# A change to a kernel

A Trainium2 kernel in raw Bass. Each change is traced through the code before it is run; then its result is given, and at the end why.

## The inputs

From the reference program:

~~~python
kernel_name = 'mk_gnn_ffn_d1_gnn_r16_6a6ccc'
~~~

The reference program's inputs, by name, type and shape:

~~~text
x: float32 [3125, 768]
src: int32 [50000]
dst: int32 [50000]
L0_gnn_W0: float32 [768, 768]
L0_gnn_al0: float32 [12, 64]
L0_gnn_ar0: float32 [12, 64]
L0_gnn_b0: float32 [768]
L0_gnn_W1: float32 [768, 768]
L0_gnn_al1: float32 [12, 64]
L0_gnn_ar1: float32 [12, 64]
L0_gnn_b1: float32 [768]
L0_gnn_W2: float32 [768, 768]
L0_gnn_al2: float32 [1, 768]
L0_gnn_ar2: float32 [1, 768]
L0_gnn_b2: float32 [768]
L0_ffn_Wr: float32 [8, 768]
L0_ffn_Wi: float32 [8, 192, 768]
L0_ffn_bi: float32 [8, 192]
L0_ffn_Wo: float32 [8, 768, 192]
L0_ffn_bo: float32 [8, 768]
~~~

## The kernel

This version passes the check below. Parts that the changes do not touch are left out, as marked.

~~~python
# ... lines 1 to 3 stand in the diff
F32 = mybir.dt.float32
F32R = mybir.dt.float32r
BF16 = mybir.dt.bfloat16
I32 = mybir.dt.int32
U32 = mybir.dt.uint32
U8 = mybir.dt.uint8
ALU = mybir.AluOpType
ACT = mybir.ActivationFunctionType
AX_X = mybir.AxisListType.X
P = 128
N, D = 3125, 768
NE = 50000
NB = -(-N // P)
NPAD = NB * P
LAST = N - (NB - 1) * P
KC = D // P
ET = -(-NE // P)
HEADS = (12, 12, 1)
HMAX = max(HEADS)
G = 5
# ... lines 24 to 35 stand in the diff
HALF = D // 2
SPLIT = ((2, 7, 10, 12, 17), (2, 7, 10, 12, 17), (1, 4, 7, 11, 14, 17))
RING = 6
EX, FF = 8, 192
F = EX * FF
# ... lines 41 to 47 stand in the diff
K_ORDER = (1, 2, 3, 4, 5, 0)
NO_NODE = -1.0
SLOPE = 0.2
EPS = 1e-5
class Chain:
    def __init__(self, eng, sem):
        self.eng, self.sem, self.base, self.turns = eng, sem, 0, 0
    def link(self, instruction):
        self.mark(instruction)
        self.follow()
    def mark(self, instruction):
        instruction.then_inc(self.sem, 1)
        self.base += 1
    def follow(self):
        self.eng.wait_ge(self.sem, self.base + self.turns)
    def enter(self, turn, per):
        self.start, self.per, self.turns = self.base, per, turn * per
    def leave(self, trips):
        assert self.base - self.start == self.per, (self.base - self.start, self.per)
        self.turns, self.base = 0, self.start + trips * self.per
class Block:
    def __init__(self, c, i=None):
# ... lines 70 to 73 left out
        self.rows = LAST if i is None and c == NB - 1 else P
# ... lines 75 to 77 left out
def gnn_ffn(nc, x, edges, gnn, ffn, out):
    with ExitStack() as ctx:
# ... lines 80 to 83 left out
        table = [nc.dram_tensor(f"table{l}", (NPAD, PITCH), F32, kind="Internal").ap()
                 for l, h in enumerate(HEADS)]
# ... lines 86 to 88 left out
        PS = ctx.enter_context(nc.psum_tensor("PS", [P, 8, 512], F32))
        with nc.sbuf_tensor("arena_h", [P, 2 * IN_ARENA * G * SLOT], BF16) as arena_h:
            pass
        arena = sb("arena", [P, IN_ARENA * G * SLOT])
        with nc.sbuf_tensor("W_rest_r", [P, 3, KC, D + 2 * HMAX], F32R) as W_rest_r:
            pass
        W = sb("W", [P, 3, KC, D + 2 * HMAX])
        with nc.sbuf_tensor("parts", [P, RING, 2, ROW], F32R) as parts:
            with nc.sbuf_tensor("S_weighted", [P, NBUF, G, P], F32) as S_weighted:
# ... lines 98 to 100 left out
        with nc.sbuf_tensor("xT_rest", [P, 2, D], F32R) as xT_rest:
            with nc.sbuf_tensor("local_rows", [P, 4 * P], BF16) as local_rows:
                below = EX * 2 * 2 * HALF - KC * (D + 2 * HMAX) - 2 * D - 2 * P
                with nc.sbuf_tensor("below_W", [P, below], F32) as below_W:
                    with nc.sbuf_tensor("W_lead", [P, KC, D + 2 * HMAX], F32R) as W_lead:
                        pass
        WoT = sb("WoT", [P, EX, 2, 2, HALF])
        WrT = sb("WrT", [P, KC * EX])
        bias = sb("bias", [P, D])
        last_bias = sb("last_bias", [P, D])
        flat_W = W[:, :, :, :].rearrange("p l k n -> p (l k n)")
        W_REST = 3 * KC * (D + 2 * HMAX) - KC * F
        W_rest = flat_W[:, 0:W_REST]
        WiT = flat_W[:, W_REST:].rearrange("p (k f) -> p k f", k=KC)
# ... lines 115 to 128 left out
        src_k = sb("src_k", [P, V], I32)
        dst_k = sb("dst_k", [P, V])
        b_k = sb("b_k", [1, V + 1], I32)
        b_g = sb("b_g", [1, NG, 4], U8)
        b_of = sb("b_of", [1, NG + ER_LEAD, 8], U8)
        ends = sb("ends", [1, NB], I32)
        turns = sb("turns", [1, NS], U8)
        erm = sb("erm", [P, NB, 2 * HMAX])
        ert = sb("ert", [P, NB, HMAX])
        erp = sb("erp", [P, NB * 3 * 2 * HMAX], BF16)
        gm = sb("gm", [P, HMAX])
        gmb = sb("gmb", [P, 2, HMAX])
        with nc.sbuf_tensor("place_first", [P, TOP, EARLY, P], BF16) as place_first:
            pass
        S = sb("S", [P, NBUF, G, P], F32R)
        with nc.sbuf_tensor("local_b", [P, NBUF, G * P], U8) as local_b:
            with nc.sbuf_tensor("ST_b", [P, NBUF, G * P], BF16) as ST_b:
                pass
        ST = sb("ST", [P, NBUF, G, P])
# ... lines 148 to 150 left out
        wt = sb("wt", [P, NBUF, G, HMAX])
        wu = sb("wu", [P, G, 2 * HMAX])
        shift = sb("shift", [P, 1])
# ... lines 154 to 157 left out
        den = sb("den", [P, NB, HMAX])
        stats = sb("stats", [P, 2, 16])
        gate = sb("gate", [P, 96])
        def rows_buf(j, q, width=D):
            return arena[:, (2 * j + q) * D:(2 * j + q) * D + width]
        def zr(q, width):
            return arena[:, 12 * D + q * (D + 2 * HMAX):12 * D + q * (D + 2 * HMAX) + width]
# ... lines 165 to 181 left out
        s_leading = sem("s_leading"); s_rest = sem("s_rest"); s_ones = sem("s_ones")
        s_tick = sem("s_tick")
        s_z = [sem(f"s_z{j}") for j in range(U)]
        s_dl = sem("s_dl"); s_local = sem("s_local"); s_lb = [sem(f"s_lb{j}") for j in range(NBUF // 2)]
        s_S = sem("s_S"); s_apart = sem("s_apart"); s_ST = sem("s_ST"); s_er = sem("s_er"); s_pre = sem("s_pre")
        s_exp = sem("s_exp"); s_msg = sem("s_msg"); s_agg = sem("s_agg"); s_acc_free = sem("s_acc_free")
# ... lines 188 to 201 left out
        AHEAD = U
        def sweep_nodes(eng, stages, chain=None, per=0, count=NB, rolled=True, start=0):
            def steps(i, ts):
# ... lines 205 to 208 left out
            if not rolled:
                steps(None, range(-max(lead for _, lead in stages), count - min(lead for _, lead in stages)))
                return
            steps(None, range(start - max(lead for _, lead in stages), 2))
            trips = (count - 4) // 2
            with eng.Fori(1, 1 + trips) as i:
                if chain:
                    chain.enter(i - 1, per)
                steps(i, (0, 1))
            if chain:
                chain.leave(trips)
            steps(None, range(2 + 2 * trips, count - min(lead for _, lead in stages)))
# ... lines 221 to 227 left out
        def z_width(l):
            return D + 2 * HEADS[l]
        def flat_banks(b):
            return PS[:, b:b + 2, :].rearrange("p b n -> p (b n)")
        def sum_width(l):
            return D + max(HEADS[l], 2)
        def table_width(l):
# ... lines 235 to 251 stand in the diff
            return group_bank(jj)[:, 0:G * 2 * HEADS[l]].rearrange("p (g h) -> p g h", g=G)
        def columns(jj):
            return group_bank(jj)[:, P:2 * P]
        def weights_of(l, jj):
# ... lines 256 to 264 stand in the diff
            return prep(0, V)
        def bk_f():
            return prep(V, V)
        def entered():
# ... lines 269 to 273 left out
        def tiles_below():
            return gate[:, 56:56 + NB - 1]
        def ert_flat(l):
            return ert[:, :, :].rearrange("p b h -> p (b h)")[:, 0:NB * HEADS[l]]
# ... lines 278 to 284 stand in the diff
            of_buffer = range(b % LN_IN, b + 1, LN_IN)
            return s_ln_in[b % LN_IN], 16 * sum(2 if n < NB - HELD else 1 for n in of_buffer)
        def ln_kept(b):
            return ln_buf(LN_IN + b % LN_ADD)
# ... lines 289 to 301 left out
        sizes |= dict.fromkeys(("place", "slot", "whole", "whole_i", "gates", "low_gates"), TOP * NB)
        sizes |= dict.fromkeys(("rising", "slots", "last_slot", "first_slot", "slots_i", "base"), EX)
        sizes |= dict.fromkeys(("expert", "number", "row", "spare", "spare_number"), NS)
        sizes |= {"not_above": EX * EX, "ended": NS * EX, "real": 2, "own_number": 2}
        def routing(name):
            at = F
            for n, size in sizes.items():
                if n == name:
                    return W_rest[:, at:at + size]
                at += size
# ... lines 312 to 317 left out
        def numbers():
            at = 8 * D + TOP * NB * NS
            return arena_h[:, at:at + 2 * TOP * NB * NS].rearrange("p (w j b s) -> p w j b s", w=2, j=TOP, b=NB)
        def at_gate():
            at = 8 * D + 3 * TOP * NB * NS
            return arena_h[:, at:at + 3 * TOP * NB * NS].rearrange("p (w j b s) -> p w j b s", w=3, j=TOP, b=NB)
# ... lines 324 to 329 left out
        def expert_buf(at, size):
            at += 4 * D + TOP * NB * NS // 2
            return arena[:, at:at + size]
# ... lines 333 to 336 left out
        def token_rows(n):
            return arena[:, n % AHEAD_X * D:(n % AHEAD_X + 1) * D]
# ... lines 339 to 344 left out
        def erm_flat(l):
            return erm[:, :, :].rearrange("p b h -> p (b h)")[:, 0:NB * 2 * HEADS[l]]
        block = ctx.enter_context(nc.Block())
        @block.sync
        def _(sp):
# ... lines 350 to 354 left out
            for l, h in enumerate(HEADS):
                used = D + (2 * h if h > 1 else h)
                sp.dma_start(table[l][0:N, used:PITCH], x[:, used - D:PITCH - D]).then_inc(s_filled, 16)
                sp.dma_start(table[l][N:NPAD, used:PITCH], x[0:NPAD - N, used - D:PITCH - D]).then_inc(s_filled, 16)
            def load(l):
                def begin(b):
                    free_again(sp, b, s_in_used, l)
                    ins = []
                    if l == 0:
                        ins.append((in0(b.q)[0:b.rows], x[bass.ds(b.row0(), b.rows), :]))
                    if l:
                        ins.append((in0(b.q), mixed[l - 1][bass.ds(b.row0(), P), :]))
                        ins.append((in1(b.q), table[l - 1][bass.ds(b.row0(), P), 0:D]))
# ... lines 368 to 370 left out
            def copy_x(b):
                sp.dma_start(out[bass.ds(b.row0(), b.rows), :], x[bass.ds(b.row0(), b.rows), :]).then_inc(s_base, 16)
            for l in range(3):
                if l:
                    sp.wait_ge(s_agg, V * l + AHEAD - 2 * G)
# ... lines 376 to 391 left out
                for g in range(0, NG, 2):
                    groups = min(2, NG - g)
# ... lines 394 to 397 left out
                    sp.dma_start(local_b[:, jj:jj + groups, :].rearrange("p g e -> p (g e)"),
                                 local[g * G:(g + groups) * G, :].rearrange("g e -> (g e)").partition_broadcast(P)
                                 ).then_inc(s_lb[jj // 2], 16)
# ... lines 401 to 413 left out
            sp.wait_ge(s_agg, V * 3 + AHEAD - 2 * G)
            for b in range(early):
                load_sums(b)
            sp.wait_ge(s_agg, V * 3 + AHEAD - G)
            for b in range(early):
                load_kept(b)
            for b in range(early, NB):
                load_kept(b)
                if b < NB - HELD:
# ... lines 423 to 434 left out
        def _(pool):
# ... lines 436 to 453 left out
            tki = gate[:, 0:4].bitcast(U32)
            pool.wait_ge(s_tki, 2)
            pool.sem_inc(s_tick)
            for c in range(4):
                n = min(P, V - c * P)
                nc.gpsimd.indirect_dma_start(ek[0:n, c * 2 * P:(c + 1) * 2 * P], None, edges[:, :],
                                             bass.IndirectOffsetOnAxis(tki[0:n, c:c + 1], 0)).then_inc(s_rows_k, 16)
            def store(l):
                def run(b):
                    pool.wait_ge(s_zr, b.n + (NB * l + 1))
                    if HEADS[l] > 1:
                        pool.wait_ge(s_tab, b.n + (NB * l + 1))
                    pool.sem_inc(s_tick)
                    nc.gpsimd.dma_start(table[l][bass.ds(b.row0(), P), 0:table_width(l)],
                                        zr(b.q, table_width(l))).then_inc(s_stored[b.q], 16)
                    if l == 1:
                        nc.gpsimd.dma_start(out[bass.ds(b.row0(), P), :], last_bias[:, :], accum_op=ALU.add).then_inc(s_bias_added, 16)
                    if l == 2:
                        nc.gpsimd.dma_start(out[bass.ds(b.row0(), P), :], zr(b.q, D), accum_op=ALU.add).then_inc(s_x_kept[b.q], 16)
# ... lines 473 to 477 left out
            def gather_tokens(n):
                if n >= AHEAD_X:
                    pool.wait_ge(s_xgTp, n - AHEAD_X + 1)
                nc.gpsimd.indirect_dma_start(token_rows(n), None, normed[:, :], bass.IndirectOffsetOnAxis(
                    token_of[:, n:n + 1].bitcast(U32), 0)).then_inc(s_xg[n % AHEAD_X], 16)
            def add_to_tokens(n):
# ... lines 484 to 490 left out
                elif n:
                    pool.wait_ge(s_added[(n + 1) % 2], 16)
                pool.sem_inc(s_tick)
                nc.gpsimd.indirect_dma_start(out[:, :], bass.IndirectOffsetOnAxis(
                    target_of[:, n:n + 1].bitcast(U32), 0), zr(n % 2, D), None, compute_op=ALU.add).then_inc(s_added[n % 2], 16)
            for l in range(3):
# ... lines 497 to 503 left out
                pool.wait_ge(s_stored[0], 16 * (NB // 2 + 1) * (l + 1))
                pool.wait_ge(s_stored[1], 16 * (NB // 2) * (l + 1))
                pool.wait_ge(s_tab, NB * (l + 1))
                pool.wait_ge(s_tables, 1)
# ... lines 508 to 520 stand in the diff
                pool.wait_ge(*ln_stored(s_kept, b, LN_OUT))
            pool.wait_ge(s_routed, 1)
            for n in range(AHEAD_X):
                gather_tokens(n)
            pool.wait_ge(s_gates, 1)
# ... lines 526 to 530 left out
        def _(act):
            ac = Chain(act, s_acts)
            def load_weights(l):
                act.dma_start(W[:, l, :, 0:D], gnn[l]["W"].rearrange("(k p) n -> p k n", p=P)).then_inc(s_w[l], 16)
# ... lines 535 to 554 left out
            def make_finish(l):
                def finish_rows(b):
                    if l == 0:
                        std(b, 0)
                    else:
                        act.wait_ge(s_stat, b.n + (NB * l + 1))
                        ac.link(nc.scalar.activation(in1(b.q), in1(b.q), ACT.Exp))
                        nc.scalar.activation(in1(b.q), in1(b.q), ACT.Identity, bias=eps[:, 1:2]).then_inc(s_std, 1)
                return finish_rows
            def lead_of_W(l, ks):
                if l:
                    act.wait_ge(s_waug, KC + l)
                for k in ks:
                    if l == 0:
                        act.wait_ge(s_waug, k + 1)
                    nc.scalar.activation(W_lead[:, k, 0:z_width(l)], W[:, l, k, 0:z_width(l)], ACT.Copy).then_inc(s_W_lead, 1)
            def node_sweep(l):
# ... lines 572 to 582 left out
                if l == 0:
                    lead_of_W(0, range(KC))
                else:
                    lead_of_W(l, K_ORDER[-1:])
                    finish_rows(Block(1))
                stages = [(xt, 1), (finish_rows, 2), (copy_z, 0)]
# ... lines 589 to 606 stand in the diff
                            weight = row[:, D:D + 1]
                            nc.scalar.activation(parts[:, n, 0, D:D + 2], weight.broadcast_to([P, 2]), ACT.Copy)
                            nc.scalar.activation(parts[:, n, 0, 0:D], row[:, 0:D], ACT.Copy,
                                                 scale=weight).then_inc(s_leading, 1)
                def close_blocks(g):
                    lo, hi = nc.values_load_multi_w_load_instructions(
                        b_g[0:1, bass.ds(g, 1), 0:2].rearrange("o g j -> o (g j)"),
                        engines=[mybir.EngineType.Activation], min_val=0, max_val=NB,
                        skip_runtime_bounds_check_because="b(k) is a sum of NB - 1 comparisons")[1]
                    with act.If(lo < hi):
                        with act.Fori(lo, hi) as b:
                            close(b)
                def close(b):
                    end = act.value_load(ends[0:1, bass.ds(b, 1)], min_val=0, max_val=V)
                    odd = (b + l) % 2
                    at = flat_PS[:, bass.ds(odd * 1024, 1024)].rearrange("p (c n) -> p c n", c=2)
                    total = HALF + max(H, 2)
                    act.wait_ge(s_agg, end + (V * l + AHEAD))
                    act.sem_inc(s_tick_act)
                    nc.scalar.activation(den[:, :, :].rearrange("p b h -> p (b h)")[:, bass.ds(b * H, H)],
                                         at[:, 1, total - H:total], ACT.Copy).then_inc(s_den, 1)
                    act.wait_ge(s_sums_st, b * 16 + 16 * (NB * l + 1))
                    act.sem_inc(s_tick_act)
                    home = held_sums(b) if l == 2 else sums[:, :]
                    nc.scalar.activation(home.rearrange("p (c n) -> p c n", c=2), at[:, :, 0:HALF], ACT.Copy).then_inc(s_sums, 1)
                    act.wait_ge(s_sums, b + (NB * l + 1))
                    act.wait_ge(s_den, b + (NB * l + 1))
                    act.sem_inc(s_tick_act)
# ... lines 635 to 645 stand in the diff
                        act.wait_ge(s_S, g + NG * l)
                    for j in range(G):
                        o = nc.scalar.activation(apart[:, j, :], iota_row[:, :], ACT.Abs, scale=-1.0,
                                                 bias=dst_k[:, bass.ds(g * G + j, 1)])
                    o.then_inc(s_apart, 1)
                    act.wait_ge(s_apart, g + (NG * sum(h > 1 for h in HEADS[:l]) + 1))
# ... lines 652 to 676 stand in the diff
                if l < 2:
                    act.wait_ge(s_agg, V * (l + 1) + AHEAD)
            for l in range(3):
                node_sweep(l)
                edge_sweep(l)
# ... lines 682 to 716 left out
            nc.scalar.activation(routing("e"), routing("d"), ACT.Exp).then_inc(s_e, 1)
# ... lines 718 to 731 left out
        def _(pe):
            pe.sem_inc(s_agg, AHEAD)
# ... lines 734 to 742 left out
            for c in range(4):
                n = min(P, V - c * P)
                last = nc.tensor.matmul(PS[0:n, 1, c:c + 1], entered()[:, c * P:c * P + n], ones[0:NB - 1, 0:1],
                                        start=True, stop=True)
            last.then_inc(s_tk, 1)
            pe.wait_ge(s_rows_f, 1)
            for j in range(2):
                for c in range(4):
                    n = min(P, V - c * P)
                    last = nc.tensor.transpose(PS[:, 2 + j, c * P:c * P + n],
                                               rows_f()[0:n, (2 * c + j) * P:(2 * c + j + 1) * P], ident[0:n, 0:n])
            last.then_inc(s_turned, 1)
            def turn_rows(l, banks):
                def turn(b):
# ... lines 757 to 760 left out
                    for k in range(KC):
# ... lines 762 to 765 left out
            def node_sweep(l):
                def product(b, ks):
                    for k in ks:
                        if b.fixed and b.n == 0 and k == K_ORDER[-1]:
                            pe.wait_ge(s_W_rest, KC * (l + 1))
                        rows = [x[:, k * P:(k + 1) * P] for x in (xT_lead(b.q), xT_rest[:, b.q, :])]
                        W_parts = W_lead[:, k, 0:z_width(l)], W_low(l, k)
                        for x_part, W_part in ((0, 0), (0, 1), (1, 0)):
                            start, stop = k == K_ORDER[0] and x_part == W_part, k == K_ORDER[-1] and x_part == 1
                            nc.tensor.matmul(PS[:, 4 + 2 * b.q, :], rows[x_part], W_parts[W_part][:, 0:512],
                                             start=start, stop=stop)
                            o = nc.tensor.matmul(PS[:, 5 + 2 * b.q, 0:z_width(l) - 512], rows[x_part],
                                                 W_parts[W_part][:, 512:z_width(l)], start=start, stop=stop)
                    return o
                def first_half(b):
                    pe.wait_ge(s_xT_rest, b.n + (NB * l + 1))
                    free_again(pe, b, s_zr, l)
                    product(b, K_ORDER[:KC // 2])
                def second_half(b):
                    product(b, K_ORDER[KC // 2:]).then_inc(s_zp, 1)
                pe.wait_ge(s_W_rest, KC * (l + 1) - (1 if l else 0))
# ... lines 787 to 789 left out
                H = HEADS[l]
# ... lines 791 to 795 left out
            def edge_sweep(l):
                H = HEADS[l]
                for bank in range(4):
                    nc.tensor.matmul(PS[:, bank, :], zeros_h[:, 0:P], zeros_h[:, :], start=True, stop=True)
                def blocks_of(g):
                    return nc.values_load_multi_w_load_instructions(
                        b_of[0:1, bass.ds(g, 1), 0:G].rearrange("o i j -> o (i j)"), engines=[mybir.EngineType.PE],
                        min_val=0, max_val=NB - 1,
                        skip_runtime_bounds_check_because="b(k) is a sum of NB - 1 comparisons")[1]
                def er_of_edges(g, jj, j, b):
                    if j == 0:
                        pe.wait_ge(s_ST, g + (NG * l + 1))
                    for part in range(3):
                        o = nc.tensor.matmul(er_of(l, jj)[:, j, :], ST_b[:, jj, j * P:(j + 1) * P],
                                             erp[:, bass.ds(b * (6 * H) + part * 2 * H, 2 * H)],
# ... lines 811 to 829 stand in the diff
                    for c, n in ((0, HALF), (1, sum_width(l) - HALF)):
                        for row in rows:
                            o = nc.tensor.matmul(flat[:, bass.ds(odd * 1024 + 512 * c, n)], onehot,
# ... lines 833 to 845 stand in the diff
                                for n in ((0, 1), (2, 3, 4))[j // 2]:
                                    er_of_edges(g + ER_LEAD, (jj + ER_LEAD) % NBUF, n, later[n])
                pe.wait_ge(s_erm, l + 1)
                for g in range(ER_LEAD):
# ... lines 850 to 858 stand in the diff
            def turn(b):
                pe.wait_ge(s_turnable, b + 1)
                if b >= 2:
                    pe.wait_ge(s_xT, NB * 3 + b - 1)
                for k in range(KC):
# ... lines 864 to 866 left out
            def logits(b):
                pe.wait_ge(s_xT, NB * 3 + b + 1)
                for k in range(KC):
                    o = nc.tensor.matmul(ln_banks(b)[0:EX, 7 * P:8 * P], WrT[:, k * EX:(k + 1) * EX], ln_xT(b)[:, k * P:(k + 1) * P],
                                         start=(k == 0), stop=(k == KC - 1))
# ... lines 872 to 915 left out
            def turn_tokens(b):
# ... lines 917 to 919 left out
                for k in range(KC):
# ... lines 921 to 923 left out
            def up(b):
                if b.q == 0:
                    experts[:] = nc.values_load_multi_w_load_instructions(
                        expert_at[0:1, bass.ds(b.turn, 1), 0:3].rearrange("o s j -> o (s j)"),
                        engines=[mybir.EngineType.PE], min_val=0, max_val=EX - 1,
                        skip_runtime_bounds_check_because="a sum of EX comparisons, limited to EX - 1")[1]
# ... lines 930 to 934 left out
                for k in range(KC):
                    o = nc.tensor.matmul(to, token_xT(b.q)[:, k * P:(k + 1) * P], WiT[:, k, bass.ds(e * FF, FF)],
                                         start=(k == 0), stop=(k == KC - 1))
                o.then_inc(s_up, 1)
            def down(b):
# ... lines 940 to 943 left out
                for c in range(2):
                    for j, rows in ((0, FH), (1, FH + 1)):
                        o = nc.tensor.matmul(PS[:, 4 + 2 * b.q + c, 0:HALF], hT(b.q)[0:rows, j * P:(j + 1) * P],
                                             flat[0:rows, bass.ds(e * (2 * D) + (2 * c + j) * HALF, HALF)],
# ... lines 948 to 964 left out
        def _(dve):
            dc = Chain(dve, s_dve)
            link = dc.link
            dve.wait_ge(s_const, 12)
            def augment(l, k, j):
                H = HEADS[l]
# ... lines 971 to 980 left out
            enter, enter_at, visit = gate[:, 8:8 + NB - 1], gate[0:NB - 1, 80:81], gate[:, 84:88]
# ... lines 982 to 1007 left out
            nc.vector.tensor_scalar(gate[:, 0:3].bitcast(U32), tile[:, 0:3], float(ET - 1), None, ALU.min).then_inc(s_tki, 1)
            nc.vector.tensor_scalar(gate[0:tail, 3:4].bitcast(U32), tile[0:tail, 3:4], float(ET - 1), None, ALU.min).then_inc(s_tki, 1)
# ... lines 1010 to 1056 left out
            def in_ready(b, l):
                per = (1, 2, 2)[l]
                uses = NB // 2 + 1 - b.q
                dve.wait_ge(s_in[b.q], 16 * per * b.turn + 16 * (per + uses * sum((1, 2, 2)[:l])))
# ... lines 1061 to 1066 left out
            def normalise(b, rows, k):
# ... lines 1068 to 1070 left out
                link(nc.vector.tensor_scalar(xr(b.q), rows, st[:, 12:13], st[:, 15:16], ALU.subtract, ALU.mult))
            def den_flat(l):
                return den[:, :, :].rearrange("p b h -> p (b h)")[:, 0:NB * HEADS[l]]
            def denominators(l, first=0, last=NB):
                some = den_flat(l)[:, first * HEADS[l]:last * HEADS[l]]
                dve.wait_ge(s_den, NB * l + last)
                link(nc.vector.tensor_scalar(some, some, 1.0e-37, None, ALU.max))
                link(nc.vector.reciprocal(some, some))
            def divided(b, u, l):
                H = HEADS[l]
                u = u.rearrange("p (h d) -> p h d", h=H)
                return nc.vector.tensor_tensor(
                    u, u, den_flat(l)[:, bass.ds(b.n * H, H)].unsqueeze(2).broadcast_to([P, H, D // H]), ALU.mult)
            def rest_of_W(l, ks, done):
                for n, k in enumerate(ks):
                    dve.wait_ge(s_W_lead, KC * l + done + n + 1)
                    nc.vector.tensor_tensor(W_low(l, k), W[:, l, k, 0:z_width(l)], f32(W_lead[:, k, 0:z_width(l)]),
                                            ALU.subtract).then_inc(s_W_rest, 1)
            def node_sweep(l):
                H = HEADS[l]
# ... lines 1091 to 1111 left out
                def end(b):
                    dve.wait_ge(s_zr, b.n + (NB * l + 1))
                    el, er = zr(b.q, D + H)[:, D:D + H], zr(b.q, D + 2 * H)[:, D + H:D + 2 * H]
                    nc.vector.tensor_copy(ert_flat(l)[:, bass.ds(b.n * H, H)], er)
                    link(nc.vector.tensor_tensor(gm[0:b.rows, 0:H], gm[0:b.rows, 0:H], el[0:b.rows], ALU.max))
                    if H > 1:
                        link(nc.vector.tensor_scalar(er, el, SLOPE, None, ALU.mult))
# ... lines 1119 to 1123 left out
                if l == 0:
                    rest_of_W(0, range(KC), 0)
                    tables()
                else:
                    dve.wait_ge(s_bias, 16 * l)
                    denominators(l - 1, 0, 2)
                    first, second = Block(0), Block(1)
                    begin(first)
                    begin(second)
                    dve.wait_ge(s_agg, V * l + AHEAD - G)
                    finish(first)
                    dve.wait_ge(s_xTp, NB * l + 1)
                    nc.vector.tensor_copy(xT_lead(0), turned_banks(l, 0)[:, 0:D]).then_inc(s_xT, 1)
                    rest_of_rows(first)
                    rest_of_W(l, K_ORDER[-1:], KC - 1)
# ... lines 1139 to 1144 left out
                else:
                    stages = [(finish, 1), (end, -1), (begin, 2), (rest_of_rows, 1)]
                    sweep_nodes(dve, stages, dc, 2 * (4 + (2 if H > 1 else 1)), start=2)
# ... lines 1148 to 1155 left out
                first, second = e3[:, :, 0:H], e3[:, :, H:2 * H]
                if H > 1:
                    link(nc.vector.tensor_reduce(shift[:, :], PS[:, 7, P:P + H], AX_X, ALU.max))
                    link(nc.vector.tensor_scalar(shift[:, :], shift[:, :], 0.0, None, ALU.max))
                    link(nc.vector.tensor_tensor(first, ert3, highest, ALU.add))
                    link(nc.vector.scalar_tensor_tensor(out=first, in0=first, scalar=SLOPE, in1=first, op0=ALU.mult, op1=ALU.max))
                    link(nc.vector.tensor_scalar(first, first, -1.0, shift[:, 0:1], ALU.mult, ALU.add))
                    link(nc.vector.scalar_tensor_tensor(out=second, in0=ert3, scalar=SLOPE, in1=first, op0=ALU.mult, op1=ALU.add))
                    link(nc.vector.tensor_tensor(first, ert3, first, ALU.add))
                else:
                    link(nc.vector.tensor_copy(first, ert3))
                    link(nc.vector.tensor_tensor(ert3, ert3, highest, ALU.add))
                    link(nc.vector.scalar_tensor_tensor(out=second, in0=ert3, scalar=SLOPE, in1=ert3, op0=ALU.mult, op1=ALU.max))
                part = [erp[:, 0:NB * 6 * H].rearrange("p (b j h) -> p b j h", b=NB, j=3)[:, :, j, :] for j in range(3)]
                link(nc.vector.tensor_copy(part[0], e3))
                link(nc.vector.tensor_tensor(e3, e3, part[0], ALU.subtract))
                link(nc.vector.tensor_copy(part[1], e3))
# ... lines 1173 to 1190 stand in the diff
                    def less_bound():
                        dc.follow()
                        dc.mark(nc.vector.tensor_tensor(u, u, er[:, :, H:2 * H], ALU.subtract))
                    def limit():
                        dc.follow()
# ... lines 1196 to 1204 stand in the diff
                        nc.vector.tensor_tensor(t, u, wu[:, :, H:2 * H], ALU.max).then_inc(s_pre, 1)
# ... lines 1206 to 1214 stand in the diff
                        nc.vector.tensor_tensor(z, z, a, ALU.mult).then_inc(s_msg, 1)
# ... lines 1216 to 1230 stand in the diff
                    else:
                        weight = row[:, D:D + 1]
# ... lines 1233 to 1265 stand in the diff
                    for q in range(2):
                        dve.wait_ge(s_stored[q], 16 * (NB // 2 + 1 - q) * (l + 1))
# ... lines 1268 to 1288 stand in the diff
            def bound(b):
                st = stats[:, b % 2, :]
                dve.wait_ge(s_std, NB + 2 * NB + b + 1)
                link(nc.vector.reciprocal(st[:, 15:16], st[:, 14:15]))
                nc.vector.scalar_tensor_tensor(out=st[:, 14:15], in0=st[:, 12:13], scalar=-1.0, in1=st[:, 15:16],
                                               op0=ALU.mult, op1=ALU.mult).then_inc(s_bound, 1)
            def summed(b):
                u = ln_sum(b)
                dve.wait_ge(*ln_loaded(b))
                if b >= NB - HELD:
# ... lines 1299 to 1325 left out
            def choose(b0, b1, choices):
# ... lines 1327 to 1350 left out
                if b1 == NB:
                    last = one[:, :, n - 1, :]
                    link(ts(last, last, real, None, ALU.mult))
# ... lines 1354 to 1372 left out
            def places_in_slots(b0, b1):
# ... lines 1374 to 1385 left out
                if b1 == NB:
                    last = place[:, :, b1 - b0 - 1:b1 - b0]
                    link(ts(last, last, real, -1.0, ALU.add, ALU.add))
# ... lines 1389 to 1412 left out
            slots, last_slot, first_slot = routing("slots"), routing("last_slot"), routing("first_slot")
# ... lines 1414 to 1432 left out
            for j in range(TOP):
                tt(at_slot()[:, j], iota_row[:, 0:NS].unsqueeze(1).broadcast_to(shape),
                   by_choice("slot")[:, j].unsqueeze(2).broadcast_to(shape), ALU.is_equal).then_inc(s_slotted, 1)
# ... lines 1436 to 1441 left out
            number, row = routing("number"), routing("row")
# ... lines 1443 to 1459 left out
            tt(target_of[:, :], row, spare, ALU.add).then_inc(s_gates, 1)
# ... lines 1461 to 1544 left out
~~~

## The check

Each version is built for the chip and then run in the instruction-level simulator with its race detector on. The run must end, and the outputs must be finite and agree with the reference within bounds. A version can fail by a data race, a semaphore race, a deadlock, NaN or inf, wrong values, a read of memory that it has not written, or a refusal by the build. The simulator fills memory that was never written with NaN and refuses most reads of bytes that still belong to an earlier tile.

## Change 1, to the kernel above

~~~diff
--- before.py
+++ after.py
@@ -1,3 +1,4 @@
+import math
 from contextlib import ExitStack
 import concourse.bass as bass
 from concourse import mybir
@@ -24,12 +25,17 @@
 NBUF = 4
 IN_ARENA = 3
 ER_LEAD = 3
-U = G * NBUF
+LAP = G * NBUF
+ROW_GROUPS = (4, 5, 5)
+U = G * max(ROW_GROUPS)
 VISITS = ET + NB - 1
 V = -(-VISITS // G) * G
 NG = V // G
-NI = -(-NG // NBUF)
-LAST_GROUPS = NG - (NI - 1) * NBUF
+LAPS = -(-NG // NBUF)
+LAST_GROUPS = NG - (LAPS - 1) * NBUF
+PERIOD = tuple(math.lcm(NBUF, n) for n in ROW_GROUPS)
+BODIES = tuple(-(-NG // n) for n in PERIOD)
+IN_LAST = tuple(NG - (n - 1) * p for n, p in zip(BODIES, PERIOD))
 ROW = D + HMAX
 PITCH = -(-(D + 2 * HMAX) // 64) * 64
 SLOT = D + 2 * HMAX
@@ -41,7 +47,7 @@
 FH = FF // 2
 TOP = 2
 LN_IN, LN_ADD, LN_OUT = 5, 5, 3
-HELD = 12
+HELD = 6
 NS = (TOP * N + EX * (P - 1)) // P
 AHEAD_X = 4
 EARLY = 16
@@ -235,17 +241,30 @@
             return D + (2 * HEADS[l] if HEADS[l] > 1 else 1)
         def slot_width(l):
             return D + 2 * HEADS[l]
-        def group_rows(l, jj):
+        def group_rows(l, jr):
             w = slot_width(l)
-            if jj < IN_ARENA:
-                home = arena[:, jj * G * w:(jj + 1) * G * w]
+            if jr < IN_ARENA:
+                home = arena[:, jr * G * w:(jr + 1) * G * w]
+            elif jr == IN_ARENA:
+                home = flat_W[:, 0:G * w]
             else:
-                home = W[:, 0, :, :].rearrange("p k n -> p (k n)")[:, 0:G * w]
+                at = KC * (D + 2 * HMAX) if l == 1 else W_REST
+                home = flat_W[:, at:at + G * w]
             return home.rearrange("p (u n) -> p u n", u=G)
-        def edge_row(l, at):
-            return group_rows(l, at // G)[:, at % G, :]
-        def edge_heads(l, jj, n=1):
-            return group_rows(l, jj)[:, :, D:D + n * HEADS[l]]
+        def row_group(l, r):
+            return r % ROW_GROUPS[l]
+        def edge_row(l, r, j):
+            return group_rows(l, row_group(l, r))[:, j, :]
+        def edge_heads(l, r, n=1):
+            return group_rows(l, row_group(l, r))[:, :, D:D + n * HEADS[l]]
+        def slots(l):
+            return G * ROW_GROUPS[l]
+        def landed(l, i, r, j):
+            slot = row_group(l, r) * G + j
+            before = sum(len(range(slot, V, slots(m))) for m in range(l))
+            return s_z[slot], 16 * (PERIOD[l] // ROW_GROUPS[l]) * i + 16 * (before + r // ROW_GROUPS[l] + 1)
+        def lap_of(l, i, r):
+            return (PERIOD[l] // NBUF) * i + r // NBUF
         def group_bank(jj):
             return PS[:, 4 + jj, :]
         def er_of(l, jj):
@@ -256,9 +275,9 @@
             return group_bank(jj)[:, 2 * P:2 * P + G * HEADS[l]].rearrange("p (g h) -> p g h", g=G)
         def split_before(l):
             left_out = [sum(at >= LAST_GROUPS * G for at in x) for x in SPLIT[:l]]
-            return NI * sum(len(x) for x in SPLIT[:l]) - sum(left_out)
+            return LAPS * sum(len(x) for x in SPLIT[:l]) - sum(left_out)
         def uses(jj):
-            return NI if jj < LAST_GROUPS else NI - 1
+            return LAPS if jj < LAST_GROUPS else LAPS - 1
         def prep(at, n):
             return ST[:, :, :, :].rearrange("p a b c -> p (a b c)")[:, at:at + n]
         def iota_f():
@@ -278,7 +297,7 @@
         def ln_buf(k):
             return arena[:, k * D:(k + 1) * D]
         def held_sums(b):
-            return flat_W[:, bass.ds((b % HELD) * D + W_REST, D)]
+            return flat_W[:, bass.ds((b % HELD) * D + (3 * KC * (D + 2 * HMAX) - HELD * D), D)]
         def ln_sum(b):
             return ln_buf(b % LN_IN) if b < NB - HELD else held_sums(b)
         def ln_loaded(b):
@@ -508,13 +527,13 @@
                 pool.wait_ge(s_filled, 16 * 2 * 3)
                 pool.sem_inc(s_tick)
                 for k in range(V):
-                    pool.wait_ge(s_agg, V * l + k + 1)
+                    pool.wait_ge(s_agg, V * l + k + 1 + AHEAD - slots(l))
                     if l == 2 and k == 12 * D // slot_width(l):
                         for q in range(2):
                             pool.wait_ge(s_x_kept[q], 16 * (NB // 2 + 1 - q))
                     nc.gpsimd.indirect_dma_start(
-                        edge_row(l, k % U)[:, 0:table_width(l)], None, table[l][:, :],
-                        bass.IndirectOffsetOnAxis(src_k[:, k:k + 1].bitcast(U32), 0)).then_inc(s_z[k % U], 16)
+                        edge_row(l, k // G, k % G)[:, 0:table_width(l)], None, table[l][:, :],
+                        bass.IndirectOffsetOnAxis(src_k[:, k:k + 1].bitcast(U32), 0)).then_inc(s_z[k % slots(l)], 16)
             for b in range(NB):
                 keep_rows(b)
             for b in range(NB - LN_OUT, NB):
@@ -589,18 +608,19 @@
                 sweep_nodes(act, stages, ac if l else None, 2, start=2 if l else 0)
             def edge_sweep(l):
                 H = HEADS[l]
-                def leading(g, i, jj):
+                def leading(i, r):
+                    g, jj = PERIOD[l] * i + r, r % NBUF
                     for j in range(G):
                         at = jj * G + j
                         if at not in SPLIT[l]:
                             continue
                         n = SPLIT[l].index(at)
-                        row = edge_row(l, at)
+                        row = edge_row(l, r, j)
                         if H > 1:
                             act.wait_ge(s_msg, g * G + (V * l + j + 1))
                         else:
                             act.wait_ge(s_exp, g + (NG * l + 1))
-                        act.wait_ge(s_agg, U * i + (V * l + at + 1))
+                        act.wait_ge(s_agg, g * G + (V * l + j + 1 + AHEAD - LAP))
                         if H > 1:
                             nc.scalar.activation(parts[:, n, 0, 0:D + H], row[:, 0:D + H], ACT.Copy).then_inc(s_leading, 1)
                         else:
@@ -635,11 +655,12 @@
                     nc.scalar.activation(at[:, :, 0:total], zeros[:, :].unsqueeze(2).broadcast_to([P, 2, total]),
                                          ACT.Copy).then_inc(s_acc_free, 1)
                     act.dma_start(mixed[l][bass.ds(b * P, P), :], home).then_inc(s_sums_st, 16)
-                def weights(g, jj):
+                def weights(i, r):
+                    g, jj = PERIOD[l] * i + r, r % NBUF
                     act.wait_ge(s_pre, g + (NG * l + 1))
                     if H > 1:
                         nc.scalar.activation(weights_of(l, jj), wt[:, jj, :, 0:H], ACT.Exp)
-                    nc.scalar.activation(edge_heads(l, jj), wt[:, jj, :, 0:H], ACT.Exp).then_inc(s_exp, 1)
+                    nc.scalar.activation(edge_heads(l, r), wt[:, jj, :, 0:H], ACT.Exp).then_inc(s_exp, 1)
                 def one_hots(g, jj):
                     act.wait_ge(s_agg, G * g + (V * l + AHEAD - (NBUF - 1) * G))
                     if l or not isinstance(g, int) or g:
@@ -652,25 +673,25 @@
                     nc.scalar.activation(S[:, jj, :, :], apart[:, :, :], ACT.Relu, scale=-1.0,
                                          bias=ones[:, 0:1]).then_inc(s_S, 1)
                 def body(i, last, first=False):
-                    groups = LAST_GROUPS if last else NBUF
-                    for jj in range(groups):
-                        g = NBUF * i + jj
-                        leading(g, i, jj)
-                        if not (last and jj == groups - 1):
-                            weights(g + 1, (jj + 1) % NBUF)
-                        if jj or not first:
+                    groups = IN_LAST[l] if last else PERIOD[l]
+                    for r in range(groups):
+                        g = PERIOD[l] * i + r
+                        leading(i, r)
+                        if not (last and r == groups - 1):
+                            weights(i, r + 1)
+                        if r or not first:
                             close_blocks(g - 1)
-                        if H > 1 and (not last or jj + 2 < groups):
-                            one_hots(g + 2, (jj + 2) % NBUF)
+                        if H > 1 and (not last or r + 2 < groups):
+                            one_hots(g + 2, (r + 2) % NBUF)
                 if H > 1:
                     for g in range(2):
                         one_hots(g, g)
                     lead_of_W(l + 1, K_ORDER[:-1])
                 weights(0, 0)
                 body(0, False, first=True)
-                with act.Fori(1, NI - 1) as i:
+                with act.Fori(1, BODIES[l] - 1) as i:
                     body(i, False)
-                body(NI - 1, True)
+                body(BODIES[l] - 1, True)
                 if l < 2:
                     make_finish(l + 1)(Block(0))
                 close_blocks(NG - 1)
@@ -811,19 +832,20 @@
                                              start=(part == 0), stop=(part == 2))
                     if j == G - 1:
                         o.then_inc(s_er, 1)
-                def add_up(g, i, jj, j, b):
+                def add_up(i, r, j, b):
+                    g, jj = PERIOD[l] * i + r, r % NBUF
                     at = jj * G + j
                     odd = (b + l) % 2
                     flat = PS[:, :, :].rearrange("p b n -> p (b n)")
                     if at in SPLIT[l]:
                         n = SPLIT[l].index(at)
-                        pe.wait_ge(s_rest, len(SPLIT[l]) * i + (n + 1 + split_before(l)))
+                        pe.wait_ge(s_rest, len(SPLIT[l]) * lap_of(l, i, r) + (n + 1 + split_before(l)))
                         onehot = S[:, jj, j, :]
                         rows = [parts[:, n, part, :] for part in range(2)]
                     else:
                         pe.wait_ge(s_msg, g * G + (V * l + j + 1))
                         onehot = f32(S[:, jj, j, :]) if H > 1 else S_weighted[:, jj, j, :]
-                        rows = [edge_row(l, at)]
+                        rows = [edge_row(l, r, j)]
                     pe.wait_ge(s_acc_free, b + (NB * l + 1))
                     if H > 1 and j == 0:
                         pe.wait_ge(s_S, g + (NG * l + 1))
@@ -833,13 +855,13 @@
                                                  row[:, c * HALF:c * HALF + n], start=False, stop=True, skip_group_check=True)
                     o.then_inc(s_agg, 1)
                 def body(i, last):
-                    groups = LAST_GROUPS if last else NBUF
-                    for jj in range(groups):
-                        g = NBUF * i + jj
-                        ahead = not last or jj + ER_LEAD < groups
+                    groups = IN_LAST[l] if last else PERIOD[l]
+                    for r in range(groups):
+                        g, jj = PERIOD[l] * i + r, r % NBUF
+                        ahead = not last or r + ER_LEAD < groups
                         now = blocks_of(g)
                         for j in range(G):
-                            add_up(g, i, jj, j, now[j])
+                            add_up(i, r, j, now[j])
                             if j == 0 and ahead:
                                 later = blocks_of(g + ER_LEAD)
                             if j in (1, 3) and ahead:
@@ -850,9 +872,9 @@
                     now = blocks_of(g)
                     for j in range(G):
                         er_of_edges(g, g, j, now[j])
-                with pe.Fori(0, NI - 1) as i:
+                with pe.Fori(0, BODIES[l] - 1) as i:
                     body(i, False)
-                body(NI - 1, True)
+                body(BODIES[l] - 1, True)
             for l in range(3):
                 node_sweep(l)
                 edge_sweep(l)
@@ -1173,18 +1195,19 @@
                 nc.vector.tensor_tensor(part[2], e3, part[1], ALU.subtract).then_inc(s_erm, 1)
             def edge_sweep(l):
                 H = HEADS[l]
-                def turned(g, i, jj):
-                    dve.wait_ge(s_lb[jj // 2], 16 * i + 16 * (uses(jj - jj % 2) * l + 1))
+                def turned(lap, jj):
+                    dve.wait_ge(s_lb[jj // 2], 16 * lap + 16 * (uses(jj - jj % 2) * l + 1))
                     nc.vector.tensor_scalar(ST_b[:, jj, :], local_b[:, jj, :], own_code[:, 0:1], None,
                                             ALU.is_equal).then_inc(s_ST, 1)
-                def exponents(g, i, jj):
+                def exponents(i, r):
+                    g, jj = PERIOD[l] * i + r, r % NBUF
                     er = er_of(l, jj)
                     t, u = wt[:, jj, :, 0:H], wu[:, :, 0:H]
                     def logits():
                         dve.wait_ge(s_er, g + (NG * l + 1))
-                        for j in range(jj * G, (jj + 1) * G):
-                            dve.wait_ge(s_z[j], 16 * i + 16 * (uses(jj) * l + 1))
-                        dc.mark(nc.vector.tensor_tensor(u, edge_heads(l, jj), er[:, :, 0:H], ALU.add))
+                        for j in range(G):
+                            dve.wait_ge(*landed(l, i, r, j))
+                        dc.mark(nc.vector.tensor_tensor(u, edge_heads(l, r), er[:, :, 0:H], ALU.add))
                     def leaky():
                         dc.follow()
                         dc.mark(nc.vector.scalar_tensor_tensor(out=u, in0=u, scalar=SLOPE, in1=u, op0=ALU.mult, op1=ALU.max))
@@ -1196,9 +1219,9 @@
                         nc.vector.tensor_scalar(t, u, 0.0, None, ALU.min).then_inc(s_pre, 1)
                     def both_logits():
                         dve.wait_ge(s_er, g + (NG * l + 1))
-                        for j in range(jj * G, (jj + 1) * G):
-                            dve.wait_ge(s_z[j], 16 * i + 16 * (uses(jj) * l + 1))
-                        dc.mark(nc.vector.scalar_tensor_tensor(out=wu[:, :, 0:2 * H], in0=edge_heads(l, jj, 2), scalar=shift[:, 0:1],
+                        for j in range(G):
+                            dve.wait_ge(*landed(l, i, r, j))
+                        dc.mark(nc.vector.scalar_tensor_tensor(out=wu[:, :, 0:2 * H], in0=edge_heads(l, r, 2), scalar=shift[:, 0:1],
                                                                in1=er, op0=ALU.subtract, op1=ALU.add))
                     def higher():
                         dc.follow()
@@ -1206,9 +1229,10 @@
                     if H > 1:
                         return both_logits, higher
                     return logits, leaky, less_bound, limit
-                def message(g, i, jj, j):
+                def message(i, r, j):
+                    g, jj = PERIOD[l] * i + r, r % NBUF
                     at = jj * G + j
-                    row = edge_row(l, at)
+                    row = edge_row(l, r, j)
                     if H > 1:
                         z = row[:, 0:D].rearrange("p (h d) -> p h d", h=H)
                         a = weights_of(l, jj)[:, j, :].unsqueeze(2).broadcast_to([P, H, D // H])
@@ -1216,15 +1240,15 @@
                     elif at in SPLIT[l]:
                         nc.vector.tensor_scalar(S[:, jj, j, :], columns(jj), dst_k[:, bass.ds(g * G + j, 1)], None,
                                                 ALU.is_equal).then_inc(s_msg, 1)
-                        rest(g, i, jj, j)
+                        rest(i, r, j)
                     else:
                         nc.vector.tensor_scalar(S_weighted[:, jj, j, :], columns(jj), dst_k[:, bass.ds(g * G + j, 1)],
                                                 row[:, D:D + 1], ALU.is_equal, ALU.mult).then_inc(s_msg, 1)
-                def rest(g, i, jj, j):
-                    at = jj * G + j
+                def rest(i, r, j):
+                    at = r % NBUF * G + j
                     n = SPLIT[l].index(at)
-                    row = edge_row(l, at)
-                    dve.wait_ge(s_leading, len(SPLIT[l]) * i + (n + 1 + split_before(l)))
+                    row = edge_row(l, r, j)
+                    dve.wait_ge(s_leading, len(SPLIT[l]) * lap_of(l, i, r) + (n + 1 + split_before(l)))
                     high, low = (parts[:, n, part, :] for part in range(2))
                     if H > 1:
                         nc.vector.tensor_tensor(low[:, 0:D + H], row[:, 0:D + H], f32(high[:, 0:D + H]), ALU.subtract).then_inc(s_rest, 1)
@@ -1233,33 +1257,32 @@
                         nc.vector.tensor_tensor(low[:, D:D + 2], weight.broadcast_to([P, 2]), f32(high[:, D:D + 2]), ALU.subtract)
                         nc.vector.scalar_tensor_tensor(out=low[:, 0:D], in0=row[:, 0:D], scalar=weight,
                                                        in1=f32(high[:, 0:D]), op0=ALU.mult, op1=ALU.subtract).then_inc(s_rest, 1)
-                def weigh(g, i, jj, steps, turn_next):
+                def weigh(i, r, steps, turn_next):
+                    g, jj = PERIOD[l] * i + r, r % NBUF
                     dve.wait_ge(s_exp, g + (NG * l + 1))
                     if H == 1:
-                        dve.wait_ge(s_agg, G * g + (V * l + G))
+                        dve.wait_ge(s_agg, G * g + (V * l + AHEAD - (NBUF - 1) * G))
                     for j in range(G):
-                        message(g, i, jj, j)
+                        message(i, r, j)
                         if H > 1 and j >= 2 and jj * G + j - 2 in SPLIT[l]:
-                            rest(g, i, jj, j - 2)
+                            rest(i, r, j - 2)
                         if j == 1 and turn_next:
-                            turned(g + NBUF, i + 1, jj)
+                            turned(lap_of(l, i, r) + 1, jj)
                         if steps and 1 <= j <= min(3, len(steps)):
                             steps[j - 1]()
                         if j == 3 and steps and H == 1:
                             steps[3]()
                 def body(i, left=NG):
-                    for jj in range(min(NBUF, left)):
-                        g = NBUF * i + jj
-                        more = jj + 1 < left
-                        steps = exponents(g + 1, i + (jj + 1) // NBUF, (jj + 1) % NBUF) if more else None
-                        weigh(g, i, jj, steps, left > NBUF + jj)
+                    for r in range(min(PERIOD[l], left)):
+                        steps = exponents(i, r + 1) if r + 1 < left else None
+                        weigh(i, r, steps, left > NBUF + r)
                 if H == 1:
                     for jj in range(NBUF):
                         o = nc.vector.tensor_copy(columns(jj), iota_row[:, :])
                     dc.link(o)
                 for jj in range(NBUF - 1):
-                    turned(jj, 0, jj)
-                turned(NBUF - 1, 0, NBUF - 1)
+                    turned(0, jj)
+                turned(0, NBUF - 1)
                 if H > 1:
                     rest_of_W(l + 1, K_ORDER[:-1], 0)
                 if H == 1:
@@ -1268,21 +1291,21 @@
                     for jj in range(2):
                         o = nc.vector.memset(group_rows(l, jj)[:, :, D + 1:D + 2], 1.0)
                     dc.link(o)
-                for step in exponents(0, 0, 0):
+                for step in exponents(0, 0):
                     step()
                 if H == 1:
                     for q in range(2):
                         dve.wait_ge(s_x_kept[q], 16 * (NB // 2 + 1 - q))
-                    for jj in range(2, NBUF):
+                    for jj in range(2, ROW_GROUPS[l]):
                         o = nc.vector.memset(group_rows(l, jj)[:, :, D + 1:D + 2], 1.0)
                     dc.link(o)
                 body(0)
-                with dve.Fori(1, NI - 2) as i:
-                    dc.enter(i - 1, (1 if H > 1 else 3) * NBUF)
+                with dve.Fori(1, BODIES[l] - 2) as i:
+                    dc.enter(i - 1, (1 if H > 1 else 3) * PERIOD[l])
                     body(i)
-                dc.leave(NI - 3)
-                body(NI - 2, NBUF + LAST_GROUPS)
-                body(NI - 1, LAST_GROUPS)
+                dc.leave(BODIES[l] - 3)
+                body(BODIES[l] - 2, PERIOD[l] + IN_LAST[l])
+                body(BODIES[l] - 1, IN_LAST[l])
             for l in range(3):
                 node_sweep(l)
                 edge_sweep(l)
~~~

### Trace

1. Hunks in order.
 - Constants: `math`; `LAP` = 20; `ROW_GROUPS` = (4,5,5); `U` = 25; `LAPS`, `PERIOD`, `BODIES`, `IN_LAST`.
 - `HELD` 12 to 6.
 - `group_rows` gets a fifth home in `flat_W`. New helpers `row_group`, `slots`, `landed`, `lap_of`.
 - `split_before` and `uses` are renamed onto `LAPS`.
 - `held_sums` moves to the end of `flat_W`.
 - Pool gathers: the `s_agg` wait, the destination and the `s_z` index.
 - ACT `leading`, `weights`, `body`: indexed by (i, r).
 - PE `add_up`, `body`: the same.
 - DVE `turned`, `exponents`, `message`, `rest`, `weigh`, `body`, memsets and trip counts.

2. Constants. ET = 391, VISITS = 415, V = 415, NG = 83, LAPS = 21, LAST_GROUPS = 3. PERIOD = (4, 20, 20), BODIES = (21, 5, 5), IN_LAST = (3, 3, 3). U = AHEAD = 25, so `s_z` has 25 semaphores and `pe.sem_inc(s_agg, AHEAD)` starts `s_agg` at 25.

3. Does every layer cover 83 groups?
 - ACT: `body(0)`, `Fori(1, BODIES-1)`, then the last body. Layer 1: 20 + 3·20 + 3 = 83.
 - PE: `Fori(0, 4)` plus the last gives 83.
 - DVE: body 0, i = 1 and 2, then `body(3, 23)` and `body(4, 3)`: 20 + 40 + 20 + 3 = 83. `dc.leave(2)` matches the two trips.
 - In `body(3, 23)`, turns happen for r ≤ 18, and g + 4 reaches 60 + 18 + 4 = 82, the last group. Complete.

4. Space in `flat_W`, in fp32 columns. One layer of W is 6·792 = 4752, and W_REST = 14256 − 9216 = 5040.
 - Group 3 in layer 1 takes 0..3960, and group 4 takes 4752..8712, inside W[1].
 - `rest_of_W(2)` and `lead_of_W(2)` read W[2], from 9504 on.
 - Layer 2 slots are 770 wide: group 3 is 0..3850, group 4 is 5040..8890.
 - Held sums start at 14256 − 4608 = 9648. They are disjoint from 8890.
 - Blocks 19..24 map modulo 6 to 1..5 and 0, all distinct.
 - The load of WiT is in lines left out.

5. Could the fifth group overwrite live W[1]? Layer 1 gathers come after `pool.wait_ge(s_stored[0], ...)` and `s_stored[1]`, which need every layer 1 node product to have been made. Those products are the last printed use of W[1], so that closes it on the printed lines. The definition of `W_low` is left out.

6. `s_agg` waits.
 - Pool: `V * l + k + 1 + AHEAD - slots(l)`. In layer 0 this is k + 6, so k = 0..19 passes at 25, and k = 20 needs 26, which is visit 0 done. In layer 1 it is 415 + k + 1, so k = 25 needs 441 = 25 + 415 + 1, which is layer 1's visit 0 done. Exact.
 - `leading` waits gG + Vl + j + 1 + 5: the visit 20 earlier, which used the same `parts` entry.
 - H == 1 `weigh` waits 5g + Vl + 10: group g − 4 is done. `one_hots` uses the same expression.

7. Layer boundaries. `sp.wait_ge(s_agg, V * 3 + AHEAD - 2 * G)` leaves groups 81 and 82 in use. Modulo 5 they are row groups 1 and 2, and modulo 4 they are also 1 and 2. `ln_buf(0..4)` covers 0..3840, inside group 0 (0..3850), whose last group 80 is done. `load_kept` waits for group 81 and then writes 3840..7680, below group 2 at 7700. The coincidence holds.

8. Split counters. `len(SPLIT[l]) * lap_of(l, i, r)` with lap = 5i + r // 4: for layer 1, i = 1, r = 3, the lap is 5 and g = 23, and 23 // 4 = 5. At r = 20, `exponents` sees jj = 0. `turned` waits on `s_lb` by the NBUF lap, the pace at which the local buffers turn. These agree.

9. `s_z` in layer 0. The gather increments `s_z[k % slots(l)]`, that is k % 20, so only semaphores 0..19. `landed(0, i, r, j)` gives 16·i + 16·(r // 4 + 1). For i = 0, r = 0 that is 16; for i = 5, r = 2 it is 96, the sixth arrival. r = 4, from `exponents(i, 3 + 1)`, maps to slot 0 with 16i + 32, also right.

10. `s_z` in layer 1, slots 0..19. For slot 0, `before` = len(range(0, 415, 20)) = 21, and layer 0 gathers with k % 20 == 0 number 21. The wait at r = 0 is 16·22 = 352, reached by the first layer 1 gather. For slot 15, range(15, 415, 20) has 20 members; the wait at r = 3 is 336, and 20 + 1 arrivals give 336.

11. `s_z` in layer 1, slots 20..24. Is `before` also right there? `row_group(1, 4)` = 4, so slot = 20 + j.
 - `before = sum(len(range(slot, V, slots(m))) for m in range(l))` with m = 0 evaluates len(range(20, 415, 20)) = 20.
 - Layer 0 never has k % 20 equal to 20. Those k (20, 40, ...) incremented `s_z[0]` instead. So `s_z[20]` stands at 0 when layer 1 begins.
 - DVE reaches `exponents(0, 4)` during r = 3 of body 0 and waits for `s_z[20]` ≥ 16·(0) + 16·(20 + 0 + 1) = 336.
 - Layer 1's gather k = 20 brings it to 16. The next one on that semaphore is k = 45, which waits for `s_agg` ≥ 415 + 46 = 461 = 25 + 415 + 21, so visit 20 must already be added. Visit 20 is in group 4.

12. Can group 4 be added without that wait? PE `add_up` for group 4 needs `s_msg` or `s_rest`, which DVE issues in `weigh` for group 4, after the blocked `both_logits`. ACT `weights(0, 4)` needs `s_pre` for group 4, which `higher` makes after the same wait. So `s_agg` cannot cover visit 20, pool stops at k = 45 at the latest, and `s_z[20]` stays at 16. No printed line increments `s_z` elsewhere, and the printed gather is indexed only by k % slots(l). The cycle does not depend on timing.

13. Remaining places.
 - DVE later assigns a local named `slots`, but `landed` closes over the outer function, and pool calls the outer one, so there is no clash.
 - Layer 2 memsets write column D + 1 = 769, while gathers write 0..768. They are disjoint, and groups 2..4 are covered before their messages.
 - Five more semaphores are needed. The total sits in lines left out; the Trainium skill ("Trainium Architecture — The Big Picture") gives 256 per core, and nothing printed suggests that this is near.

14. Weighing. Spaces, trip counts and `s_agg` distances hold, and layer 0 keeps its old slot pattern, so nothing printed fails before layer 1. The fault met first is the `s_z[20]` wait of 336 against a value of 16, certain on every schedule. The forecast is that DVE stops in layer 1 at group 4's logits, with pool, PE and ACT stalling behind it.

Verdict before the run: it deadlocks (chance of passing: 3 in 100).

### Result

The version deadlocked.

~~~text
DeadlockException: Deadlock detected!
simulate(): machine quiescent with 5 timeline(s) still parked — deadlock:
  Core 0: DVE waits for PL, PL waits for PE, PE waits for DVE.
  The program has branches, so an instruction said to be still to come may never run.
  Core 0: DVE is stuck at I-39706 (EventSemaphore, just before kernel.py:1224): s_z20 (Sem171) is 16 and must be >= 336. PL I-2625 (DMACopy, kernel.py:534) would add 16, but comes 7 instructions after I-2612, where PL is stuck; 30 more instructions would add to it.
  Core 0: PL is stuck at I-2612 (RegisterMove, just before kernel.py:534): s_agg (Sem187) is 457 and must be >= 458. PE I-20484 (Matmult, kernel.py:854) adds 1 on each pass of its loop, and PE is stuck in that loop at I-21380; 229 more instructions would add to it.
  Core 0: PE is stuck at I-21380 (RegisterAlu, just before kernel.py:854): s_rest (Sem148) is 108 and must be >= 109. DVE I-39715 (TensorTensor, kernel.py:1254) would add 1, but comes 7 instructions after I-39706, where DVE is stuck; 169 more instructions would add to it.
  Core 0: ACT is stuck at I-8350 (EventSemaphore, just before kernel.py:625): s_msg (Sem186) is 432 and must be >= 433. DVE I-39709 (TensorTensor, kernel.py:1239) would add 1, but comes 3 instructions after I-39706, where DVE is stuck; 612 more instructions would add to it.
  Core 0: SP is stuck at I-271 (DMACopy, kernel.py:417): s_ST (Sem182) is 91 and must be >= 93. DVE I-39720 (TensorScalarPtr, kernel.py:1200) would add 1, but comes 10 instructions after I-39706, where DVE is stuck; 117 more instructions would add to it.
~~~

## Trying a fix

Steps 11 and 12 found this fault: the message's `s_z20` at 16 against 336 is `landed` crediting layer 0 with 20 arrivals on a slot it lacks. A repair must count only layers whose `slots(m)` exceeds `slot`, correcting layer 2 too.

~~~diff
--- before.py
+++ after.py
@@ -262,5 +262,5 @@
         def landed(l, i, r, j):
             slot = row_group(l, r) * G + j
-            before = sum(len(range(slot, V, slots(m))) for m in range(l))
+            before = sum(len(range(slot, V, slots(m))) for m in range(l) if slot < slots(m))
             return s_z[slot], 16 * (PERIOD[l] // ROW_GROUPS[l]) * i + 16 * (before + r // ROW_GROUPS[l] + 1)
         def lap_of(l, i, r):
~~~

For slots 20 to 24, layer 1's first wait becomes 16 and layer 2's becomes 16·(16 + 1) = 272, matching 16 earlier arrivals per slot; slots 0 to 19 keep their counts. The patch adds no traffic. What remains is whatever the deadlock hid: a fifth row group that removes ordering once implied by the gathers, and left-out lines that use `HELD` or load `WiT`. The printed waits on `s_agg` and `s_leading` cover the reuse, so a pass is likely. Chance of passing: 84 in 100.

The patched version passed the check.

The pass confirms, for the simulator, the corrected `before` in layers 1 and 2 and the rest of change 1 as a whole; the patched version was not run on a chip. The patch cures the fault and gives up nothing: it adds no wait, and layer 1 and layer 2 keep their five row groups. No printed place repeats the slip. No run tested the `HELD` or `flat_W` hunks alone.

## Why change 1 failed

A wait on a semaphore that keeps counting across layers must credit each earlier layer with exactly the increments that it made on that semaphore, and then add those of its own layer; here the gather's index `k % slots(l)` decides which layer feeds which slot. Before the change every layer used the same 20 slots, so `uses(jj) * l` was the right count for each of them.

The rule is counter arithmetic in the code. A chip would hang too (not run): the debugging-hangs page of the Trainium skill names an unsatisfiable set of semaphore waits as a usual cause of hangs.

The trace in hindsight. The forecast was right, by the real cause. Step 11 decided it. Step 12 gave k = 45 only as the latest point where pool stops. The message puts it at k = 42, because DVE blocks within group 3 and visit 17 is never added.

The pass of the patched version supports, for the simulator, the `s_agg` distances, layouts and trip counts of steps 3 to 8. It also settles there the doubts that rested on lines left out: the load of WiT (step 4), `W_low` (step 5) and the semaphore total (step 13).

To carry over. When a ring of slots gets a different size per layer and its semaphores keep counting across layers, recount for each slot what every earlier layer really added, especially slots that a smaller ring never had: `range(slot, V, n)` is not empty for a slot from n up to V - 1.
